# A change to a kernel

A Trainium2 kernel in raw Bass. Each change is traced through the code before it is run; then its result is given, and at the end why.

## The inputs

The reference program's inputs, by name, type and shape:

~~~text
x: float32 [100000, 128]
src: int32 [25000]
dst: int32 [25000]
edge_attr_4: float32 [25000, 4]
edge_attr_8: float32 [25000, 8]
edge_type_8: int32 [25000]
edge_weight: float32 [25000]
node_vec1: float32 [100000, 1]
node_vec1_n2: float32 [100000, 1]
L0_gnn_weight: float32 [128, 128]
L0_gnn_bias: float32 [128]
L1_gnn_W1: float32 [128, 128]
L1_gnn_b1: float32 [128]
L1_gnn_Wg: float32 [128, 128]
L1_gnn_att_src: float32 [1, 4, 32]
L1_gnn_att_dst: float32 [1, 4, 32]
L1_gnn_bias_g: float32 [128]
L1_gnn_W2: float32 [128, 128]
L1_gnn_b2: float32 [128]
L2_gnn_hyperedge_weight: float32 [20000]
L2_gnn_W: float32 [128, 128]
L2_gnn_b: float32 [128]
L3_gnn_w1_s: float32 [32, 32]
L3_gnn_w1_v: float32 [32, 32]
L3_gnn_Wfc1: float32 [8, 64]
L3_gnn_Wfc2: float32 [64, 128]
L3_gnn_w2_s: float32 [2, 32, 32]
L3_gnn_w2_v: float32 [2, 32, 32]
~~~

## The kernel

This version passes the check below. Parts that the changes do not touch are left out, as marked.

~~~python
import math
from contextlib import ExitStack
import concourse.bass as bass
from concourse import mybir
N, E, D = 100000, 25000, 128
M = 20000
H, C = 4, 32
MUL, NSC, HID = 32, 8, 64
P = 128
TILES = math.ceil(E / P)
EP = TILES * P
F = 256
LANES = EP // F
GROUP = 4
NG = TILES // GROUP
GE = GROUP * P
UNROLL = 4
ROW = 132
# ... lines 19 to 41 left out
class Group:
    def __init__(self, step, place):
        self.step, self.place = step, place
        self.g = step * UNROLL + place
        self.slot = place % 2
    def use(self, slots=2):
        return self.step * (UNROLL // slots) + self.place // slots
    def before(self, n=1):
        carry = -((self.place - n) // UNROLL)
        return Group(self.step - carry if carry else self.step, (self.place - n) % UNROLL)
    def after(self):
        return Group(self.step + 1, 0) if self.place == UNROLL - 1 else Group(self.step, self.place + 1)
    def from_(self, n):
        return not isinstance(self.g, int) or self.g >= n
def group(g):
    return Group(g // UNROLL, g % UNROLL)
class Slots:
# ... lines 59 to 65 left out
    def of(self, G):
# ... lines 67 to 74 left out
class Order:
    def __init__(self, eng, sem):
        self.eng, self.sem, self.base, self.off = eng, sem, 0, 0
    def done(self, ins):
        self.off += 1
        ins.then_inc(self.sem, 1)
        return self.off
    def need(self, at):
        self.eng.wait_ge(self.sem, self.base + at)
    def link(self, ins):
        self.need(self.done(ins))
def for_groups(eng, body, order=None):
# ... lines 87 to 95 left out
        for place in range(UNROLL):
# ... lines 97 to 100 left out
        order.base, order.off = 0, first + (NG // UNROLL - 1) * UNROLL * steady
    assert NG % UNROLL == 1
    body(group(NG - 1))
def build_gnn(nc, x, src, dst, edge_attr_4, edge_attr_8, edge_weight, node_vec1, node_vec1_n2,
# ... lines 105 to 113 left out
    he_dram = nc.dram_tensor("he", (EP, D), fp32).ap()
# ... lines 115 to 117 left out
    s2_dram = nc.dram_tensor("s2", (EP, D), fp32).ap()
    ctx = ExitStack()
    with ctx:
# ... lines 121 to 124 left out
        bank = [ctx.enter_context(nc.psum_tensor(f"bank{k}", [P, 512], fp32)) for k in range(8)]
        big = sb("big", [P, TILES * ROW])
        work = sb("work", [P, 14736])
# ... lines 128 to 132 left out
        key_col = {k: sb(f"key_{k}", [P, TILES]) for k in ("dst", "src")}
        last_col = sb("last_col", [P, TILES])
# ... lines 135 to 139 left out
        idx = {k: sb(f"idx_{k}", [P, TILES], i32)
# ... lines 141 to 143 left out
        pos = sb("pos", [P, F], i32)
# ... lines 145 to 195 left out
        vec = sem("vec_order")
# ... lines 197 to 224 left out
        def loop_sems(name, words):
            out = {}
            for w in words.split():
                out[w] = [sem(f"{name}_{w}{k}") for k in range(2)] if w.endswith("_") else sem(f"{name}_{w}")
            return out
# ... lines 230 to 239 stand in the diff
        h_stored = Slots([sem(f"h_stored{k}") for k in range(2)], [("GAT", 16)])
        h_in = Slots([sem(f"h_in{k}") for k in range(UNROLL)], [("GATSUM", 16)])
        d1_stored = Slots([sem(f"d1_stored{k}") for k in range(2)], [("GATSUM", 16)])
        s2_stored = Slots([sem(f"s2_stored{k}") for k in range(UNROLL)], [("HYPSUM", 16)])
        d1_in = Slots([sem(f"d1_in{k}") for k in range(2)], [("TP", 16)])
        hes_stored = Slots([sem(f"he_stored{k}") for k in range(2)], [("HYP", 16)])
        w_stored = Slots([sem(f"w_stored{k}") for k in range(2)], [("HYPSUM", 16)])
        w_in = Slots([sem(f"w_in{k}") for k in range(2)], [("TP", 16)])
        recs_in = Slots([sem(f"recs_in{k}") for k in range(UNROLL)], [("BY_DST", 64)])
        rows_in = Slots([sem(f"rows_in{k}") for k in range(UNROLL)],
                        [("BY_SRC", 64), ("GCN", 64), ("GAT", 128), ("HYP", 64), ("HYPSUM", 64), ("TP", 64)])
        added = Slots([sem(f"added{k}") for k in range(UNROLL)], [("GCN", 64), ("HYPSUM", 64), ("TP", 64)])
        flags_at = Slots([sem(f"flags_at{k}") for k in range(UNROLL)],
                         [("GCN", 16), ("GATSUM", 16), ("HYP", 16), ("HYPSUM", 16), ("TP", 16)])
        def ring(start, size, n=2, dt=fp32):
            out = [work[:, start + k * size:start + (k + 1) * size] for k in range(n)]
            return [o.bitcast(dt) for o in out] if dt != fp32 else out
# ... lines 257 to 259 left out
        in_r = ring(0, 512, UNROLL)
# ... lines 261 to 264 left out
        uT_r = ring(7536, 512)
        diag_r = ring(8560, 512)
        dl_r = ring(9584, GROUP * ROW)
        dl4h_r = dl_r + ring(2400, GROUP * ROW)
        z_r = ring(10640, 512)
        t1_r = ring(11664, 512)
        row_r = ring(12688, 512)
        wide_r = ring(6496, 1024, 1) + ring(8560, 1024, 1)
        x3_r = ring(6496, 512)
        d1_r = ring(13712, 512)
        dl, kp = work[0:LANES, 0:256], work[0:LANES, 256:512]
        jump_e, jump_o = work[0:LANES, 512:641], work[0:LANES, 644:773]
        step_e = [work[0:LANES, 6496 + k * 512:7008 + k * 512] for k in range(2)]
# ... lines 278 to 286 stand in the diff
        uT2_r = ring(7536, 1024)
        feat_r = ring(9584, 1024)
        t_t = work[:, 2912:3296]
        w_r = ring(11632, 1024)
        hT_s = work[:, 2400:2912]
        def t4(ap, c=128):
            return ap.rearrange("p (t c) -> p t c", c=c)
        def wide(ap, n=128):
# ... lines 295 to 297 left out
        def cols4(tile, G, width=4):
            return tile[:, bass.ds(G.g * width, width)] if not isinstance(G.g, int) else tile[:, G.g * width:(G.g + 1) * width]
        def at(ap, G, n):
# ... lines 301 to 313 left out
        def dense_chunk(eng, seq, i, q):
# ... lines 315 to 319 left out
            eng.tensor_tensor(d_[:, :, 0:D], d_[:, :, 0:D], over(wts["C"][:, :], CHUNK), ALU.add).then_inc(dense_sum[q], 1)
# ... lines 321 to 323 left out
        def load_flags(eng, G, which, S):
            if G.from_(UNROLL):
                eng.wait_ge(S["chained"], G.g - (UNROLL - 1))
            k = flags_dram[which]
            part = k[bass.ds(G.g * GE, GE)] if not isinstance(G.g, int) else k[G.g * GE:(G.g + 1) * GE]
            eng.dma_start(flag_r[G.place], part.partition_broadcast(P)).then_inc(flags_at.of(G), 16)
        @block.sync
        def _(sp):
# ... lines 332 to 337 left out
            for to, of in SMALL_LOADS:
                sp.dma_start(to, of).then_inc(weights_in, 16)
# ... lines 340 to 361 left out
            def load_chunk(i, q):
# ... lines 363 to 365 left out
                sp.dma_start(dense[q][:, :, 0:D], rows_at(lane_rows, i, q)).then_inc(dense_in[q], 16)
# ... lines 367 to 370 left out
            def step(i):
# ... lines 372 to 401 left out
            for_groups(sp, lambda G: load_flags(sp, G, "src", GCN))
# ... lines 403 to 421 left out
            def body(G):
                load_flags(sp, G, "dst", GATSUM)
                if G.from_(UNROLL):
                    sp.wait_ge(GATSUM["h"], G.g - (UNROLL - 1))
                sp.dma_start(in_r[G.place], at(h_dram, G, 512)).then_inc(h_in.of(G), 16)
                if G.from_(UNROLL):
                    store(G.before(UNROLL))
# ... lines 429 to 436 left out
            def body(G):
                load_flags(sp, G, "clip", HYP)
                if G.from_(3):
                    store(G.before(3))
# ... lines 441 to 452 left out
            def body(G):
                load_flags(sp, G, "src", HYPSUM)
                if G.from_(2):
                    store(G.before(2))
                    store_sums(G.before(2))
# ... lines 458 to 464 left out
            def body(G):
                load_flags(sp, G, "dst", TP)
                if G.from_(2):
                    sp.wait_ge(TP["kept"], G.g - 1)
                sp.dma_start(t4(d1_r[G.slot]), rows_of(d1_dram, G)).then_inc(d1_in.of(G), 16)
# ... lines 470 to 472 left out
        def _(pool):
# ... lines 474 to 487 left out
            def gathers(name, table_ap, of, free=None, columns=ROW, ring_=rows_r, done_before=0):
                def body(G):
                    if G.from_(UNROLL):
                        if free is None:
                            rows_in.wait(pool, name, G.before(UNROLL))
                        else:
                            pool.wait_ge(free, G.g + (done_before - UNROLL + 1))
                    for j, f in enumerate(of):
                        for t in range(GROUP):
# ... lines 497 to 499 left out
                            g_.indirect_dma_start(to, None, table_ap,
                                                  bass.IndirectOffsetOnAxis(ap=f[:, at_:at_ + 1], axis=0)
                                                  ).then_inc(of_rows(name).of(G), 16)
                return body
            def adds(name, of, ready, ring_=None):
                def body(G):
                    pool.wait_ge(ready, G.g + 1)
                    if G.from_(UNROLL):
                        added.wait(pool, name, G.before(UNROLL))
                    for k in range(GROUP):
                        at_ = G.g * GROUP + k
                        row = big[:, at_ * ROW:(at_ + 1) * ROW] if ring_ is None else ring_[G.place][:, k * ROW:(k + 1) * ROW]
                        g_.indirect_dma_start(table[:, :], bass.IndirectOffsetOnAxis(ap=of[:, at_:at_ + 1], axis=0),
                                              row, None, compute_op=ALU.add).then_inc(added.of(G), 16)
                return body
            def every_group(body):
                for g in range(NG):
                    body(group(g))
# ... lines 518 to 545 left out
            rows_in.wait_all(pool, "GCN")
            every_group(adds("GCN", idx["add_s"], GCN["kept"]))
            added.wait_all(pool, "GCN")
            stage_end(pool, 2)
            def body(G):
                if G.from_(UNROLL):
                    pool.wait_ge(GAT["taken"], G.g - (UNROLL - 1))
                for of, to in ((idx["src_d"], big[:, G.g * GROUP * ROW:(G.g + 1) * GROUP * ROW]), (idx["dst_d"], rows_r[G.place])):
                    for t in range(GROUP):
                        at_ = G.g * GROUP + t
                        g_.indirect_dma_start(to[:, t * ROW:(t + 1) * ROW], None, table,
                                              bass.IndirectOffsetOnAxis(ap=of[:, at_:at_ + 1], axis=0)
                                              ).then_inc(rows_in.of(G), 16)
# ... lines 559 to 562 left out
            every_group(gathers("HYP", d1_dram, [idx["run_d"]], HYP["taken"], D, in_r))
            stage_end(pool, 6)
            take = gathers("HYPSUM", he_dram, [idx["last_s"]], HYPSUM["turned"], D)
            add = adds("HYPSUM", idx["add_s"], HYPSUM["kept"], dl4h_r)
            def body(G):
                take(G)
                if G.from_(3):
                    add(G.before(3))
            every_group(body)
            for g in (NG - 3, NG - 2, NG - 1):
# ... lines 573 to 580 stand in the diff
        def _(pe):
            T = nc.tensor
            count = [0]
            def asked_next():
                count[0] += 1
                pe.wait_ge(asked, count[0])
            def flip_blocks(of, cols_of, n_in, width):
                for b in range(2):
                    last = T.transpose(bank[0][0:width, b * n_in:(b + 1) * n_in], cols_of(of, b), ident[0:n_in, 0:n_in])
# ... lines 590 to 592 left out
            def carries(n, row):
# ... lines 594 to 597 left out
                T.transpose(bank[1][0:LANES, 256:256 + n], row[0:n, :], ident[0:n, 0:n]).then_inc(answered, 1)
# ... lines 599 to 617 left out
            before = count[0]
# ... lines 619 to 625 left out
            with pe.If(unsorted < 1):
                pe.wait_ge(asked, count[0])
                pe.sem_inc(answered, count[0] - before)
# ... lines 629 to 653 left out
            def turn_tiles(G, S, of, out):
                if G.from_(2):
                    pe.wait_ge(S["chained"], G.g - 1)
# ... lines 657 to 659 left out
            def turn(G):
                pe.wait_ge(GCN["diag"], G.g + 1)
                pe.wait_ge(GCN["h"], G.g + 1)
                if G.from_(2):
                    pe.wait_ge(GCN["chained"], G.g - 1)
# ... lines 665 to 670 left out
                last.then_inc(GCN["turned"], 1)
            def delta(G):
                pe.wait_ge(GCN["chained"], G.g + 1)
                if G.from_(2):
                    pe.wait_ge(GCN["kept"], G.g - 1)
                for t in range(GROUP):
                    T.matmul(bank[4 + G.slot][:, t * P:(t + 1) * P], uT_r[G.slot][:, t * P:(t + 1) * P],
                             wts["W0"][:, :], start=True, stop=True)
                for t in range(GROUP):
                    last = T.matmul(bank[6 + G.slot][:, t:t + 1], row_r[G.slot][0:1, t * P:(t + 1) * P], one[0:1, 0:1],
                                    start=True, stop=True)
# ... lines 682 to 695 stand in the diff
                    T.matmul(o, step_e[G.slot][:, c], jump_e, start=True, stop=False)
                    last = T.matmul(o, step_o[G.slot][:, c], jump_o, start=False, stop=True)
                last.then_inc(MAPS["ranked"], 1)
            for_groups(pe, rank)
# ... lines 700 to 707 stand in the diff
            for_groups(pe, place)
            stage_end(pe, 2)
            def turn(G):
                pe.wait_ge(GAT["h"], G.g + 1)
                if G.from_(2):
# ... lines 713 to 717 left out
            def project(G):
                pe.wait_ge(GAT["hTs"], G.g + 1)
                if G.from_(2):
                    pe.wait_ge(GAT["kept"], G.g - 1)
# ... lines 722 to 732 left out
            def body(G):
                turn(G)
                if G.from_(1):
                    project(G.before())
# ... lines 737 to 758 left out
            def turn(G):
                pe.wait_ge(GATSUM["h"], G.g + 1)
                turn_tiles(G, GATSUM, h_r[G.slot], bank[G.slot]).then_inc(GATSUM["turned"], 1)
            def delta(G):
                pe.wait_ge(GATSUM["z"], G.g + 1)
                if G.from_(2):
                    pe.wait_ge(GATSUM["kept"], G.g - 1)
                for t in range(GROUP):
                    last = T.matmul(bank[4 + G.slot][:, t * P:(t + 1) * P], z_r[G.slot][:, t * P:(t + 1) * P],
                                    wts["W2T"][:, :], start=True, stop=True)
                last.then_inc(GATSUM["delta"], 1)
            def body(G):
                turn(G)
                if G.from_(2):
                    delta(G.before(2))
# ... lines 774 to 777 left out
            def turn(G):
                pe.wait_ge(HYP["h"], G.g + 1)
                turn_tiles(G, HYP, h_r[G.slot], bank[G.slot]).then_inc(HYP["turned"], 1)
            def back(G):
                pe.wait_ge(HYP["chained"], G.g + 1)
# ... lines 783 to 787 left out
            def body(G):
                turn(G)
                if G.from_(1):
                    back(G.before())
# ... lines 792 to 794 left out
            def turn(G):
                rows_in.wait(pe, "HYPSUM", G)
                turn_tiles(G, HYPSUM, rows_r[G.place], bank[G.slot]).then_inc(HYPSUM["turned"], 1)
            def delta(G):
                pe.wait_ge(HYPSUM["chained"], G.g + 1)
                if G.from_(1):
                    pe.wait_ge(HYPSUM["kept"], G.g)
                for t in range(GROUP):
                    last = T.matmul(bank[2][:, t * P:(t + 1) * P], uT_r[G.slot][:, t * P:(t + 1) * P],
                                    wts["L2T"][:, :], start=True, stop=True)
                last.then_inc(HYPSUM["delta"], 1)
            def net_in(G):
                pe.wait_ge(HYPSUM["at"], G.g + 1)
                for t in range(GROUP):
                    last = T.transpose(bank[3][0:NSC, t * P:(t + 1) * P], small[G.slot][:, t * NSC:(t + 1) * NSC], ident[:, :])
                last.then_inc(HYPSUM["atT"], 1)
            def net_mid(G):
                pe.wait_ge(HYPSUM["atTs"], G.g + 1)
                T.matmul(bank[5][0:HID, :], fc1[:, :], row_r[0][0:NSC, :], start=True, stop=True).then_inc(HYPSUM["fc"], 1)
            def net_out(G):
                pe.wait_ge(HYPSUM["fcs"], G.g + 1)
                if G.from_(1):
                    pe.wait_ge(HYPSUM["ws"], G.g)
                for t in range(GROUP):
# ... lines 819 to 824 stand in the diff
                net_mid(G)
# ... lines 826 to 831 stand in the diff
            def turn(G):
                pe.wait_ge(TP["h"], G.g + 1)
                if G.from_(1):
                    pe.wait_ge(TP["hTs"], G.g)
                for t in range(GROUP):
# ... lines 837 to 846 left out
            def turn_features(G):
                pe.wait_ge(TP["feat"], G.g + 1)
                if G.from_(2):
                    pe.wait_ge(TP["chained"], G.g - 1)
# ... lines 851 to 854 left out
                last.then_inc(TP["turned"], 1)
            def delta(G):
                pe.wait_ge(TP["chained"], G.g + 1)
                if G.from_(1):
                    pe.wait_ge(TP["kept"], G.g)
                for t in range(GROUP):
                    o = bank[7][:, t * P:(t + 1) * P]
                    T.matmul(o, uT2_r[G.slot][:, t * P:(t + 1) * P], wts["B2a"][:, :], start=True, stop=False)
                    last = T.matmul(o, uT2_r[G.slot][:, 512 + t * P:512 + (t + 1) * P], wts["B2b"][:, :], start=False, stop=True)
                last.then_inc(TP["delta"], 1)
            def body(G):
                turn(G)
                linear(G)
                if G.from_(1):
                    turn_features(G.before())
                if G.from_(2):
                    delta(G.before(2))
# ... lines 872 to 877 left out
        def _(act):
            S_ = nc.scalar
            act.wait_ge(pads_ready, 1)
            full, rest = E // F, E % F
            for to, of in ((src_i, src), (dst_i, dst)):
                act.dma_start(to[0:full, :], of[0:full * F].rearrange("(q f) -> q f", f=F)).then_inc(ids_in, 16)
                act.dma_start(to[full:full + 1, 0:rest], of[full * F:E].unsqueeze(0)).then_inc(ids_in, 16)
# ... lines 885 to 891 left out
            for to, of, c in ((at4_in, edge_attr_4, 4), (at8_in, edge_attr_8, 8)):
                act.dma_start(to[0:full, :], of[0:full * F, :].rearrange("(q f) c -> q (f c)", f=F)).then_inc(raw_in, 16)
# ... lines 894 to 898 left out
            def keep_records(name, to, n):
                def body(G):
                    of_rows(name).wait(act, name, G)
                    S_.copy(cols4(to, G, 4 * n).rearrange("p (t c) -> p t c", c=n),
                           rows_r[G.place][:, 0:4 * REC].rearrange("p (t c) -> p t c", c=REC)[:, :, 0:n]
                           ).then_inc(R["taken"], 1)
# ... lines 905 to 908 left out
            with act.If(unsorted < 1):
# ... lines 910 to 912 left out
                act.sem_inc(R["taken"], NG)
            def exchange_keys(which, n_keys, n_done):
                act.wait_ge(keys_ready, n_keys)
                k = keys_dram[which]
                act.dma_start(k[1:EP + 1].rearrange("(q f) -> q f", f=F), keyl).then_inc(keys_stored, 16)
                act.dma_start(k[0:1].unsqueeze(0), edge_mark[0:1, 0:1]).then_inc(keys_stored, 16)
                act.dma_start(k[EP + 1:EP + 2].unsqueeze(0), edge_mark[0:1, 1:2]).then_inc(keys_stored, 16)
                act.wait_ge(keys_stored, 48 * n_done)
            def neighbours(which, n):
                k = keys_dram[which]
                act.dma_start(prevl, k[0:EP].rearrange("(q f) -> q f", f=F)).then_inc(keys_in, 16)
                act.dma_start(nextl, k[2:EP + 2].rearrange("(q f) -> q f", f=F)).then_inc(keys_in, 16)
# ... lines 925 to 939 left out
            act.wait_ge(R["taken"], 2 * NG)
# ... lines 941 to 948 left out
            def norm(G, S, v, h, tiles, stat):
                act.wait_ge(S["norm"], G.g + 1)
                for t in range(tiles):
                    last = S_.activation(h[:, t * P:(t + 1) * P], v(t), ACT.Relu, bias=stat[:, 8 + t:9 + t],
                                        scale=stat[:, t:t + 1])
                last.then_inc(S["h"], 1)
            def keep(G):
                act.wait_ge(GCN["delta"], G.g + 1)
                to = cols4(big, G, GROUP * ROW).rearrange("p (t c) -> p t c", c=ROW)
                S_.copy(to[:, :, 0:D], t4(bank[4 + G.slot][:, :]))
                S_.copy(to[:, :, COL_DV], bank[6 + G.slot][:, 0:GROUP]).then_inc(GCN["kept"], 1)
            def weigh(G):
                w4 = cols4(rec_s, G, 16)
                for t in range(GROUP):
                    c = slice(t * P, (t + 1) * P)
                    last = S_.mul(diag_r[G.slot][:, c], ident[:, :], w4[:, 4 * t + R_W:4 * t + R_W + 1])
                last.then_inc(GCN["diag"], 1)
            def body(G):
                deviations(G, GCN, GROUP)
                if G.from_(2):
# ... lines 969 to 981 stand in the diff
                if G.from_(2):
                    h_stored.wait(act, "GAT", G.before(2))
                S_.copy(hst_r[G.slot], bank[4 + G.slot][:, :]).then_inc(GAT["kept"], 1)
            def body(G):
                deviations(G, GAT, W8)
                if G.from_(2):
                    act.wait_ge(GAT["hT"], G.g - 1)
                norm(G, GAT, lambda t: v8[G.slot][:, t * P:(t + 1) * P], h8[G.slot], W8, small[G.slot])
                if G.from_(2):
                    keep(G.before(2))
                act.wait_ge(GAT["hT"], G.g + 1)
                for k in range(2):
                    last = S_.copy(hT8[G.slot][:, k * 512:(k + 1) * 512], bank[2 * G.slot + k][:, :])
                last.then_inc(GAT["hTs"], 1)
# ... lines 996 to 998 left out
            act.wait_ge(GAT["kept"], NG)
            stage_end(act, 3)
            act.dma_start(keyl, keys_dram["dst"][1:EP + 1].rearrange("(q f) -> q f", f=F)).then_inc(keys_in, 16)
            act.dma_start(prevl, keys_dram["dst"][0:EP].rearrange("(q f) -> q f", f=F)).then_inc(keys_in, 16)
            act.dma_start(nextl, keys_dram["dst"][2:EP + 2].rearrange("(q f) -> q f", f=F)).then_inc(keys_in, 16)
# ... lines 1004 to 1006 left out
            S_.activation(alb, alb, ACT.Exp).then_inc(exp_done, 1)
            act.wait_ge(exp_done, 1)
            stage_end(act, 4)
            def biased(G):
                act.wait_ge(GATSUM["chained"], G.g + 1)
                if G.from_(2):
                    act.wait_ge(GATSUM["z"], G.g - 1)
                S_.activation(t1_r[G.slot], uT_r[G.slot], ACT.Identity, bias=cols[:, 1:2]).then_inc(GATSUM["biased"], 1)
            def keep(G):
                act.wait_ge(GATSUM["delta"], G.g + 1)
                if G.from_(2):
                    d1_stored.wait(act, "GATSUM", G.before(2))
                S_.copy(dl_r[G.slot][:, 0:512], bank[4 + G.slot][:, :]).then_inc(GATSUM["kept"], 1)
            def body(G):
                if G.from_(1):
                    biased(G.before())
                if G.from_(2):
                    keep(G.before(2))
# ... lines 1025 to 1029 left out
            S_.activation(wt_col[:, :], wt_col[:, :], ACT.Sqrt).then_inc(roots, 1)
            stage_end(act, 5)
            def keep(G):
                act.wait_ge(HYP["he"], G.g + 1)
                if G.from_(2):
                    hes_stored.wait(act, "HYP", G.before(2))
                s4 = cols4(hsc_col, G)
                for t in range(GROUP):
                    last = S_.mul(dl_r[G.slot][:, t * P:(t + 1) * P], bank[4 + G.slot][:, t * P:(t + 1) * P], s4[:, t:t + 1])
                last.then_inc(HYP["hes"], 1)
            def body(G):
                deviations(G, HYP, GROUP)
                if G.from_(2):
                    act.wait_ge(HYP["turned"], G.g - 1)
                norm(G, HYP, lambda t: cols4(big, G, GROUP * ROW)[:, t * ROW:t * ROW + D], h_r[G.slot], GROUP, small[G.slot])
                if G.from_(2):
                    keep(G.before(2))
# ... lines 1047 to 1050 left out
            def keep(G):
                act.wait_ge(HYPSUM["delta"], G.g + 1)
                if G.from_(UNROLL):
                    added.wait(act, "HYPSUM", G.before(UNROLL))
                    s2_stored.wait(act, "HYPSUM", G.before(UNROLL))
                s4 = cols4(dvis_s, G)
                for t in range(GROUP):
                    last = S_.mul(dl4h_r[G.place][:, t * ROW:t * ROW + D], bank[2][:, t * P:(t + 1) * P], s4[:, t:t + 1])
                last.then_inc(HYPSUM["kept"], 1)
# ... lines 1060 to 1100 left out
        def _(dve):
            V = nc.vector
            order = Order(dve, vec)
            link, done, need = order.link, order.done, order.need
# ... lines 1105 to 1124 left out
            def to_int(ap):
                return ap.bitcast(i32)
            def turn_signs(k):
                of, by = (pos[:, :], 30) if k == 0 else (gray, 31 - k)
                link(V.tensor_scalar(flip, of, by, SIGN, ALU.logical_shift_left, ALU.bitwise_and))
                link(V.tensor_tensor(to_int(sort_b[0]), to_int(sort_b[0]), flip, ALU.bitwise_xor))
            def step(bufs, b, dist, ask_pe=False):
# ... lines 1132 to 1134 left out
                ins = V.tensor_tensor(y_[:, :, 1, :], x_[:, :, 0, :], x_[:, :, 1, :], ALU.max)
# ... lines 1136 to 1299 left out
            def meanwhile(k):
# ... lines 1301 to 1319 left out
                V.tensor_copy(rec3[:, :, R_LAST].rearrange("p (q b) -> p b q", b=2),
                              bank[0][:, 0:TILES].rearrange("p (b q) -> p b q", b=2)).then_inc(recs_ready, 1)
# ... lines 1322 to 1337 left out
            to_cols(V.tensor_copy(fa, keyl), key_col["src"][:, :])
            dve.wait_ge(R["taken"], 2 * NG)
# ... lines 1340 to 1343 left out
            def variances(G, S, tiles):
                plain(dve)
                s = small[G.slot]
                for t in range(tiles):
                    ins = V.bn_aggr(s[:, 80 + 2 * t:82 + 2 * t], s[:, 16 + 6 * t:22 + 6 * t])
                    if t < tiles - 1:
                        done(ins)
                ins.then_inc(S["var"], 1)
# ... lines 1352 to 1357 left out
            def scales(G, S, tiles):
# ... lines 1359 to 1361 left out
                V.scalar_tensor_tensor(s[:, 8:8 + tiles], s[:, 80:80 + 2 * tiles:2], -1.0, s[:, 0:tiles],
                                       ALU.mult, ALU.mult).then_inc(S["norm"], 1)
# ... lines 1364 to 1366 left out
            def chain(G, S, name, banks, ring_, free):
                flags_at.wait(dve, name, G)
                dve.wait_ge(S["turned"], G.g + 1)
                if G.from_(2):
                    dve.wait_ge(S[free], G.g - 1)
                if G.from_(1):
                    dve.wait_ge(S["chained"], G.g)
                for k, b in enumerate(banks):
                    o = 512 * k
                    ins = run_scan(G, ring_[G.slot][:, o:o + 512], ring_[1 - G.slot][:, o + 511:o + 512], b[:, :])
                ins.then_inc(S["chained"], 1)
            V.memset(kp, 0.0).then_inc(lanes_free, 1)
            def front(G):
                rows_in.wait(dve, "GCN", G)
                r = cols4(big, G, GROUP * ROW).rearrange("p (t c) -> p t c", c=ROW)
                if G.from_(2):
                    dve.wait_ge(GCN["turned"], G.g - 1)
                done(V.tensor_tensor(t4(v_r[G.slot]), r[:, :, 0:D], over(wts["C"][:, :], GROUP), ALU.subtract))
                done(V.tensor_copy(small[G.slot][:, 64:68], r[:, :, COL_HW]))
                need(order.off)
                done(V.tensor_copy(r[:, :, D:COL_DV], wide(zero_col[:, :].broadcast_to([P, GROUP]), 3)))
                statistics(G, GCN, lambda t: v_r[G.slot][:, t * P:(t + 1) * P], GROUP)
            def chains(G):
                flags_at.wait(dve, "GCN", G)
                dve.wait_ge(GCN["turned"], G.g + 1)
                if G.from_(2):
                    dve.wait_ge(GCN["delta"], G.g - 1)
                if G.from_(1):
                    dve.wait_ge(GCN["chained"], G.g)
                run_scan(G, row_r[G.slot][0:1, :], row_r[1 - G.slot][0:1, 511:512], bank[2 + G.slot][0:1, :], slice(0, 1))
# ... lines 1397 to 1406 stand in the diff
                            1.0, None, ALU.max).then_inc(roots, 1)
            dve.wait_ge(roots, 2)
            link(V.reciprocal(dvis_s[:, :], dvis_s[:, :]))
            dve.wait_ge(lanes_in, 32)
            done(V.tensor_tensor(jump_e[:, 0:P], dl[:, 0:P], kp[:, 0:P], ALU.subtract))
            done(V.tensor_tensor(jump_o[:, 0:P], dl[:, P:F], dl[:, 0:P], ALU.subtract))
            done(V.memset(jump_e[:, P:P + 1], 1.0))
            link(V.memset(jump_o[:, P:P + 1], 1.0))
            link(V.tensor_scalar(to_int(tmp_c), idx["e_s"][:, :], P - 1, None, ALU.bitwise_and))
# ... lines 1416 to 1423 stand in the diff
                    dve.wait_ge(MAPS["ranked"], G.g - 1)
                done(V.tensor_scalar(step_e[G.slot], flag_r[G.place][0:LANES, :], dl[:, 0:1], None, ALU.is_ge))
                V.tensor_scalar(step_o[G.slot], flag_r[G.place][0:LANES, :], dl[:, P:P + 1], None, ALU.is_ge
                                ).then_inc(MAPS["step"], 1)
# ... lines 1428 to 1438 stand in the diff
                        done(ins)
                ins.then_inc(MAPS["counted"], 1)
            def body(G):
                steps(G)
                if G.from_(1):
                    counts(G.before())
            for_groups(dve, body, order)
# ... lines 1446 to 1475 stand in the diff
                done(V.tensor_tensor(small[G.slot][:, 112:128], bank[6 + G.slot][:, 0:16], att_c[:, :], ALU.add))
                need(order.off)
                V.scalar_tensor_tensor(cols4(al, G, 16), small[G.slot][:, 112:128], 0.2, small[G.slot][:, 112:128],
                                       ALU.mult, ALU.max).then_inc(GAT["logits"], 1)
            def body(G):
# ... lines 1481 to 1483 left out
                rs = cols4(big, G, GROUP * ROW).rearrange("p (t c) -> p t c", c=ROW)
                rd = rows_r[G.place].rearrange("p (t c) -> p t c", c=ROW)
                done(V.tensor_tensor(t4(v8[G.slot])[:, 0:GROUP], rs[:, :, 0:D], over(wts["K1"][:, :], GROUP), ALU.subtract))
                need(order.off)
# ... lines 1488 to 1490 left out
                V.tensor_copy(cols4(sc_d, G, 16).rearrange("p (t c) -> p t c", c=4), rd[:, :, D:ROW]
                              ).then_inc(GAT["taken"], 1)
# ... lines 1493 to 1534 left out
            def front(G):
                if G.from_(2):
                    dve.wait_ge(GATSUM["turned"], G.g - 1)
# ... lines 1538 to 1542 left out
            def leaky(G):
                dve.wait_ge(GATSUM["biased"], G.g + 1)
                if G.from_(2):
                    dve.wait_ge(GATSUM["delta"], G.g - 1)
# ... lines 1547 to 1549 left out
            def body(G):
                front(G)
                if G.from_(2):
                    leaky(G.before(2))
                if G.from_(1):
                    chain(G.before(), GATSUM, "GATSUM", [bank[1 - G.slot]], uT_r, "biased")
# ... lines 1556 to 1570 left out
            def front(G):
                rows_in.wait(dve, "HYP", G)
                r = cols4(big, G, GROUP * ROW).rearrange("p (t c) -> p t c", c=ROW)[:, :, 0:D]
                V.tensor_tensor(r, r, t4(in_r[G.place]), ALU.add).then_inc(HYP["taken"], 1)
                dve.wait_ge(HYP["taken"], G.g + 1)
                plain(dve)
                statistics(G, HYP, lambda t: cols4(big, G, GROUP * ROW)[:, t * ROW:t * ROW + D], GROUP)
            def scale(G):
# ... lines 1579 to 1582 left out
                V.scalar_tensor_tensor(s[:, 8:8 + GROUP], s[:, 80:80 + 2 * GROUP:2], -1.0, s[:, 0:GROUP],
                                       ALU.mult, ALU.mult).then_inc(HYP["norm"], 1)
            def body(G):
                front(G)
                if G.from_(1):
                    chain(G.before(), HYP, "HYP", [bank[1 - G.slot]], uT_r, "he")
                scale(G)
# ... lines 1590 to 1594 left out
            def widen(G):
                dve.wait_ge(HYPSUM["ws"], G.g + 1)
                if G.from_(2):
                    w_stored.wait(dve, "HYPSUM", G.before(2))
                w = t4(t1_r[G.slot]).rearrange("p t (k c) -> p t k c", c=MUL)
                to = wide_r[G.slot].rearrange("p (t k c) -> p t k c", t=GROUP, c=MUL)
                y = cols4(rec, G, GROUP * REC).rearrange("p (t c) -> p t c", c=REC)
                def times(k_to, n, w_, y_):
                    return V.tensor_tensor(to[:, :, k_to:k_to + n, :], w_.broadcast_to([P, GROUP, n, MUL]),
                                           y[:, :, R_A4 + y_:R_A4 + y_ + n].unsqueeze(3).broadcast_to([P, GROUP, n, MUL]),
                                           ALU.mult)
                done(times(0, 1, w[:, :, 0:1, :], 0))
# ... lines 1607 to 1616 stand in the diff
                rows_in.wait(dve, "TP", G)
                if G.from_(2):
                    dve.wait_ge(TP["h"], G.g - 1)
                r = cols4(big, G, GROUP * ROW).rearrange("p (t c) -> p t c", c=ROW)
                V.tensor_tensor(t4(x3_r[G.slot]), t4(in_r[G.place]), over(wts["K2"][:, :], GROUP), ALU.add
                                ).then_inc(TP["taken"], 1)
                dve.wait_ge(TP["taken"], G.g + 1)
                done(V.tensor_tensor(t4(x3_r[G.slot]), t4(x3_r[G.slot]), r[:, :, 0:D], ALU.add))
                need(order.off)
                statistics(G, TP, lambda t: x3_r[G.slot][:, t * P:(t + 1) * P], GROUP)
                scales(G, TP, GROUP)
            def features(G):
# ... lines 1629 to 1640 left out
                V.tensor_tensor(f[:, :, 0:4, :], e_[:, :, 0:32].unsqueeze(2).broadcast_to([P, GROUP, 4, MUL]),
                                w[:, :, 0:4, :], ALU.mult).then_inc(TP["feat"], 1)
            def chain2(G):
                chain(G, TP, "TP", [bank[3 + 2 * G.slot], bank[4 + 2 * G.slot]], uT2_r, "delta")
            def keep(G):
                dve.wait_ge(TP["delta"], G.g + 1)
# ... lines 1647 to 1649 left out
                for t in range(GROUP):
                    c = slice(t * P, (t + 1) * P)
                    ins = V.scalar_tensor_tensor(to[:, t * ROW:t * ROW + D], bank[7][:, c], b4[:, 4 * t + 1:4 * t + 2],
# ... lines 1653 to 1656 left out
                ins.then_inc(TP["kept"], 1)
            def body(G):
                front(G)
                if G.from_(1):
                    features(G.before())
                if G.from_(2):
                    chain2(G.before(2))
                if G.from_(3):
                    keep(G.before(3))
# ... lines 1666 to 1695 left out
~~~

## The check

Each version is built for the chip and then run in the instruction-level simulator with its race detector on. The run must end, and the outputs must be finite and agree with the reference within bounds. A version can fail by a data race, a semaphore race, a deadlock, NaN or inf, wrong values, a read of memory that it has not written, or a refusal by the build. The simulator fills memory that was never written with NaN and refuses most reads of bytes that still belong to an earlier tile.

## Change 1, to the kernel above

~~~diff
--- before.py
+++ after.py
@@ -230,10 +230,10 @@
         R = loop_sems("rec", "taken")
         GCN = loop_sems("gcn", "var dev norm h diag turned chained delta kept")
         GAT = loop_sems("gat", "var dev taken norm h hT hTs hh kept logits")
-        MAPS = loop_sems("maps", "step ranked counted onehot placed")
+        MAPS = loop_sems("maps", "step ranked counted signed onehot placed")
         GATSUM = loop_sems("gatsum", "h turned chained biased z delta kept")
         HYP = loop_sems("hyp", "var dev taken norm h turned chained he hes")
-        HYPSUM = loop_sems("hypsum", "turned chained delta kept at atT atTs fc fcs w ws wide")
+        HYPSUM = loop_sems("hypsum", "onehot placed turned chained delta kept at atT atTs fc fcs w ws wide")
         TP = loop_sems("tp", "taken var dev norm h hT hTs e feat turned chained delta kept")
         lanes_free, lanes_in = sem("lanes_free"), sem("lanes_in")
         keys_at = Slots([sem(f"keys_at{k}") for k in range(UNROLL)], [("MAPS", 16)])
@@ -278,9 +278,11 @@
         step_o = [work[0:LANES, 9584 + k * 512:10096 + k * 512] for k in range(2)]
         junk = ring(1024, 128, 8)
         iota_f = work[:, 10880:11136]
-        n_le, n_eq, n_blk, row_f, col_f, run_f, tmp_c = (work[:, 11136 + k * TILES:11136 + (k + 1) * TILES] for k in range(7))
-        place_r = ring(2400, GROUP * 2 * TILES)
+        n_sign, n_eq, n_blk, row_f, col_f, run_f, tmp_c = (work[:, 11136 + k * TILES:11136 + (k + 1) * TILES] for k in range(7))
+        place_r = ring(2400, GROUP * TILES)
         hot_r = ring(5536, 512)
+        place_s, hot_s = work[:, 3456:3456 + GROUP * TILES], work[:, 13712:14224]
+        iota_s, row_s, col_s = work[:, 4240:4240 + TILES], work[:, 13200:13200 + TILES], work[:, 13396:13396 + TILES]
         v8 = ring(2400, 1024)
         h8 = ring(4448, 1024)
         hT8 = ring(6496, 1024)
@@ -573,8 +575,16 @@
                 add(group(g))
             added.wait_all(pool, "HYPSUM")
             stage_end(pool, 7)
-            every_group(gathers("TP", s2_dram, [idx["sum_s"]], TP["taken"], D, in_r))
-            every_group(adds("TP", idx["add_d"], TP["kept"]))
+            take = gathers("TP", s2_dram, [idx["sum_s"]], TP["taken"], D, in_r)
+            add = adds("TP", idx["add_d"], TP["kept"])
+            late = 6
+            def body(G):
+                take(G)
+                if G.from_(late):
+                    add(group(G.g - late))
+            every_group(body)
+            for g in range(NG - late, NG):
+                add(group(g))
             added.wait_all(pool, "TP")
             stage_end(pool, 8)
         @block.tensor
@@ -682,14 +692,16 @@
                 last.then_inc(GCN["delta"], 1)
             def body(G):
                 turn(G)
-                if G.from_(1):
-                    delta(G.before())
+                if G.from_(2):
+                    delta(G.before(2))
             for_groups(pe, body)
+            delta(group(NG - 2))
             delta(group(NG - 1))
             def rank(G):
                 pe.wait_ge(MAPS["step"], G.g + 1)
                 if G.from_(2):
                     pe.wait_ge(MAPS["counted"], G.g - 1)
+                    pe.wait_ge(MAPS["signed"], G.g - 1)
                 for t in range(GROUP):
                     c = slice(t * P, (t + 1) * P)
                     o = bank[2 * G.slot + t // 2][:, t % 2 * F:t % 2 * F + P + 1]
@@ -700,8 +712,8 @@
             def place(G):
                 pe.wait_ge(MAPS["onehot"], G.g + 1)
                 for t in range(GROUP):
-                    last = T.matmul(bank[4][:, 0:2 * TILES], hot_r[G.slot][:, t * P:(t + 1) * P],
-                                    place_r[G.slot][:, t * 2 * TILES:(t + 1) * 2 * TILES],
+                    last = T.matmul(bank[4][:, 0:TILES], hot_r[G.slot][:, t * P:(t + 1) * P],
+                                    place_r[G.slot][:, t * TILES:(t + 1) * TILES],
                                     start=isinstance(G.g, int) and G.g == 0 and t == 0,
                                     stop=isinstance(G.g, int) and G.g == NG - 1 and t == GROUP - 1)
                 last.then_inc(MAPS["placed"], 1)
@@ -819,6 +831,13 @@
                     last = T.matmul(bank[6][:, t * P:(t + 1) * P], z_r[0][0:HID, t * P:(t + 1) * P], fc2[:, :],
                                     start=True, stop=True)
                 last.then_inc(HYPSUM["w"], 1)
+            def place(G):
+                pe.wait_ge(HYPSUM["onehot"], G.g + 1)
+                for t in range(GROUP):
+                    last = T.matmul(bank[7][:, 0:TILES], hot_s[:, t * P:(t + 1) * P], place_s[:, t * TILES:(t + 1) * TILES],
+                                    start=isinstance(G.g, int) and G.g == 0 and t == 0,
+                                    stop=isinstance(G.g, int) and G.g == NG - 1 and t == GROUP - 1)
+                last.then_inc(HYPSUM["placed"], 1)
             def body(G):
                 net_in(G)
                 turn(G)
@@ -826,6 +845,7 @@
                 if G.from_(1):
                     delta(G.before())
                 net_out(G)
+                place(G)
             for_groups(pe, body)
             delta(group(NG - 1))
             stage_end(pe, 7)
@@ -969,13 +989,23 @@
                     act.wait_ge(GCN["turned"], G.g - 1)
                 weigh(G)
                 norm(G, GCN, lambda t: v_r[G.slot][:, t * P:(t + 1) * P], h_r[G.slot], GROUP, small[G.slot])
-                if G.from_(2):
-                    keep(G.before(2))
+                if G.from_(3):
+                    keep(G.before(3))
             for_groups(act, body)
+            keep(group(NG - 3))
             keep(group(NG - 2))
             keep(group(NG - 1))
             act.wait_ge(roots, 1)
             S_.activation(dvis_s[:, :], dvis_s[:, :], ACT.Sqrt).then_inc(roots, 1)
+            def signs(G):
+                act.wait_ge(MAPS["ranked"], G.g + 1)
+                key, s = cols4(key_col["src"], G), cols4(n_sign, G)
+                for t in range(GROUP):
+                    last = S_.activation(junk[4 + t], bank[2 * G.slot + t // 2][:, t % 2 * F:t % 2 * F + P], ACT.Sign,
+                                        bias=key[:, t:t + 1], scale=-1.0, accum_out=s[:, t:t + 1])
+                last.then_inc(MAPS["signed"], 1)
+            for_groups(act, signs)
+            act.wait_ge(MAPS["signed"], NG)
             stage_end(act, 2)
             def keep(G):
                 act.wait_ge(GAT["hh"], G.g + 1)
@@ -1397,10 +1427,11 @@
                 run_scan(G, uT_r[G.slot], uT_r[1 - G.slot][:, 511:512], bank[G.slot][:, :]).then_inc(GCN["chained"], 1)
             def body(G):
                 front(G)
-                if G.from_(1):
-                    chains(G.before())
+                if G.from_(2):
+                    chains(G.before(2))
                 scales(G, GCN, GROUP)
             for_groups(dve, body, order)
+            chains(group(NG - 2))
             chains(group(NG - 1))
             dve.wait_ge(GCN["kept"], NG)
             V.tensor_scalar(dvis_s[:, :], big[:, :].rearrange("p (t c) -> p t c", c=ROW)[:, :, COL_DV],
@@ -1416,8 +1447,8 @@
             link(V.tensor_copy(row_f, to_int(tmp_c)))
             link(V.tensor_scalar(to_int(tmp_c), idx["e_s"][:, :], 7, None, ALU.logical_shift_right))
             link(V.tensor_copy(col_f, to_int(tmp_c)))
-            link(V.tensor_scalar(to_int(n_le), pos[:, 0:TILES], F - 1, None, ALU.bitwise_and))
-            link(V.tensor_copy(iota_f[:, 0:TILES], to_int(n_le)))
+            link(V.tensor_scalar(to_int(n_eq), pos[:, 0:TILES], F - 1, None, ALU.bitwise_and))
+            link(V.tensor_copy(iota_f[:, 0:TILES], to_int(n_eq)))
             def steps(G):
                 keys_at.wait(dve, "MAPS", G)
                 if G.from_(2):
@@ -1428,11 +1459,10 @@
             def counts(G):
                 dve.wait_ge(MAPS["ranked"], G.g + 1)
                 need(order.off)
-                key, le, eq, blk = (cols4(c, G) for c in (key_col["src"], n_le, n_eq, n_blk))
+                key, eq, blk = (cols4(c, G) for c in (key_col["src"], n_eq, n_blk))
                 for t in range(GROUP):
                     w = bank[2 * G.slot + t // 2][:, t % 2 * F:t % 2 * F + P]
-                    for k, (c, op) in enumerate(((le, ALU.is_le), (eq, ALU.is_equal))):
-                        done(V.tensor_scalar(junk[2 * t + k], w, key[:, t:t + 1], None, op, ALU.add, accum_out=c[:, t:t + 1]))
+                    done(V.tensor_scalar(junk[t], w, key[:, t:t + 1], None, ALU.is_equal, ALU.add, accum_out=eq[:, t:t + 1]))
                 for k in range(2):
                     ins = V.tensor_copy(blk[:, 2 * k:2 * k + 2], bank[2 * G.slot + k][:, P:2 * F:F])
                     if k == 0:
@@ -1446,30 +1476,31 @@
             counts(group(NG - 1))
             dve.wait_ge(MAPS["counted"], NG)
             need(order.off)
-            link(V.tensor_scalar(run_f, n_blk, float(P), float(-P - 1 - EP), ALU.mult, ALU.add))
-            link(V.tensor_tensor(run_f, run_f, n_le, ALU.add))
+            dve.wait_ge(MAPS["signed"], NG)
+            link(V.tensor_tensor(n_sign, n_sign, n_eq, ALU.add))
+            link(V.tensor_scalar(n_sign, n_sign, 0.5, float(P // 2 - P - 1 - EP), ALU.mult, ALU.add))
+            link(V.scalar_tensor_tensor(run_f, n_blk, float(P), n_sign, ALU.mult, ALU.add))
             link(V.tensor_tensor(n_eq, n_eq, n_blk, ALU.min))
             link(V.tensor_scalar(n_eq, n_eq, 1.0, None, ALU.min))
             link(V.tensor_tensor(run_f, run_f, n_eq, ALU.mult))
             link(V.tensor_scalar(run_f, run_f, float(EP), None, ALU.add))
+            def onehot(G, hot, place, iota, row_c, col_c, of_c):
+                row, col, of = (cols4(c, G) for c in (row_c, col_c, of_c))
+                for t in range(GROUP):
+                    done(V.tensor_scalar(hot[:, t * P:(t + 1) * P], iota[:, 0:P], row[:, t:t + 1], None, ALU.is_equal))
+                    ins = V.tensor_scalar(place[:, t * TILES:(t + 1) * TILES], iota[:, 0:TILES], col[:, t:t + 1], of[:, t:t + 1],
+                                          ALU.is_equal, ALU.mult)
+                    if t < GROUP - 1:
+                        done(ins)
+                need(order.off)
+                return ins
             def onehots(G):
                 if G.from_(2):
                     dve.wait_ge(MAPS["placed"], G.g - 1)
-                row, col, of = cols4(row_f, G), cols4(col_f, G), [cols4(c, G) for c in (last_col, run_f)]
-                for t in range(GROUP):
-                    done(V.tensor_scalar(hot_r[G.slot][:, t * P:(t + 1) * P], iota_f[:, 0:P], row[:, t:t + 1], None, ALU.is_equal))
-                    for k in range(2):
-                        o = (2 * t + k) * TILES
-                        ins = V.tensor_scalar(place_r[G.slot][:, o:o + TILES], iota_f[:, 0:TILES], col[:, t:t + 1],
-                                              of[k][:, t:t + 1], ALU.is_equal, ALU.mult)
-                        if t < GROUP - 1 or k == 0:
-                            done(ins)
-                need(order.off)
-                ins.then_inc(MAPS["onehot"], 1)
+                onehot(G, hot_r[G.slot], place_r[G.slot], iota_f, row_f, col_f, run_f).then_inc(MAPS["onehot"], 1)
             for_groups(dve, onehots, order)
             dve.wait_ge(MAPS["placed"], NG)
-            link(V.tensor_copy(idx["sum_s"][:, :], bank[4][:, 0:TILES]))
-            link(V.tensor_copy(idx["run_d"][:, :], bank[4][:, TILES:2 * TILES]))
+            link(V.tensor_copy(idx["run_d"][:, :], bank[4][:, 0:TILES]))
             stage_end(dve, 2)
             def logits(G):
                 dve.wait_ge(GAT["hh"], G.g + 1)
@@ -1607,10 +1638,21 @@
                 done(times(1, 3, w[:, :, 1:2, :], 1))
                 done(times(4, 1, w[:, :, 2:3, :], 0))
                 times(5, 3, w[:, :, 3:4, :], 1).then_inc(HYPSUM["wide"], 1)
+            link(V.tensor_scalar(to_int(place_s[:, 0:TILES]), pos[:, 0:TILES], F - 1, None, ALU.bitwise_and))
+            link(V.tensor_copy(iota_s, to_int(place_s[:, 0:TILES])))
+            link(V.tensor_scalar(to_int(place_s[:, 0:TILES]), idx["e_s"][:, :], P - 1, None, ALU.bitwise_and))
+            link(V.tensor_copy(row_s, to_int(place_s[:, 0:TILES])))
+            link(V.tensor_scalar(to_int(place_s[:, 0:TILES]), idx["e_s"][:, :], 7, None, ALU.logical_shift_right))
+            link(V.tensor_copy(col_s, to_int(place_s[:, 0:TILES])))
             def body(G):
                 chain(G, HYPSUM, "HYPSUM", [bank[G.slot]], uT_r, "delta")
                 widen(G)
+                if G.from_(1):
+                    dve.wait_ge(HYPSUM["placed"], G.g)
+                onehot(G, hot_s, place_s, iota_s, row_s, col_s, last_col).then_inc(HYPSUM["onehot"], 1)
             for_groups(dve, body, order)
+            dve.wait_ge(HYPSUM["placed"], NG)
+            link(V.tensor_copy(idx["sum_s"][:, :], bank[7][:, 0:TILES]))
             link(V.memset(big[:, :].rearrange("p (t c) -> p t c", c=ROW)[:, :, D:ROW], 0.0))
             stage_end(dve, 7)
             def front(G):
~~~

### Trace

**1. Hunks in order.**
- Semaphores: MAPS gains `signed`; HYPSUM gains `onehot`, `placed`.
- Views: `n_le` becomes `n_sign`. `place_r` halves to 2×784 words. `place_s`, `hot_s`, `iota_s`, `row_s`, `col_s` are new.
- Pool, TP: gathers and table adds interleave, adds six groups late.
- PE, GCN: `delta` lags two groups, with one more tail call.
- PE, MAPS: `rank` also waits for `signed`; `place` writes 196 columns of bank 4.
- PE, HYPSUM: new `place` into bank 7.
- ACT: GCN `keep` lags three groups; new `signs` loop reads banks 0..3.
- DVE: GCN `chains` lags two; `counts` keeps only equality; the run formula changes; the one-hot helper is shared; `sum_s` is now made in HYPSUM.

**2. Constants.** TILES = 196, EP = 25088, LANES = 98, NG = 49, GE = 512. NG % 4 = 1, as asserted.

**3. Do the new views overlap live data?** `place_s` is 3456..4240, `iota_s` 4240..4436, `row_s` 13200..13396, `col_s` 13396..13592, `hot_s` 13712..14224. In HYPSUM, `dl4h_r` holds 9584..10640 and 2400..3456, ending where `place_s` begins. `row_r[0]` ends at 13200, and the printed HYPSUM code uses only `row_r[0]`. `t1_r` ends at 12688. `wide_r` holds 6496..7520 and 8560..9584. `hot_s` is `d1_r[0]`, loaded only in the TP body. The bases of `rows_r`, `flag_r`, `h_r` and `small` are left out. No printed view collides.

**4. GCN with longer lags, middle group G = 10.** DVE runs front(10), chains(8), scales(10). chains(8) waits `turned` >= 9 and `delta` >= 7. delta(6) is in PE body 8, after turn(8). It needs `chained` >= 7 (DVE body 8) and `kept` >= 5, which is keep(4), in ACT body 7. turn(10) waits `chained` >= 9, thus chains(8), which precedes scales(10) on DVE. ACT keep(7) waits `delta` >= 8, which is PE body 9. The graph advances.

First trips: bodies 0 and 1 run no chain, and turn(0), turn(1) have no `chained` wait. Body 2 runs chains(0), which turn(2) needs at `chained` >= 1. Tail: chains(47), chains(48); delta(47), delta(48); keep(46), keep(47), keep(48). Nothing is skipped. delta(48) waits `kept` >= 47, given by keep(46).

**5. GCN buffer reuse.** chains(G) overwrites `uT_r` and `row_r` after `delta` >= G-1, so delta(G-2) has read that slot. Banks `slot` and `2 + slot` are rewritten by turn(G) after chains(G-2). Flags use four places, and `load_flags` waits `chained` >= G-3, hence chains(G-4). Two extra groups of lag fit.

**6. Is the sign formula right?** ACT sums sign(key - w) over 128 columns: lt - gt. Adding eq gives 2·le - 128. Half of that plus `P // 2 - P - 1 - EP` is le - 128 - 1 - EP; adding 128·`n_blk` gives the old value. The sum uses `n_eq` before the `min` lines alter it. All are exact integers in fp32, and lt - gt + eq is even.

**7. Who orders `n_sign` and its banks?** `signs` waits `ranked` >= G+1. `rank` at G waits both `counted` and `signed` >= G-1 before rewriting banks 2·slot and 2·slot+1, so both readers of G-2 have finished. DVE waits `signed` >= 49 before using `n_sign`. Its former integer scratch use moved to `n_eq`, linked before any count. ACT may read PSUM and write fp32 SBUF, so the operands are legal.

**8. Can ACT and DVE touch one bank together?** Both signs(G) and counts(G) start on `ranked` >= G+1 and read the same two banks, with nothing between them. The Trainium skill's PSUM page says two engines reading one bank and quadrant at once raise a collision on the chip, reads included. No data changes, so an ordinary read/write race check has no conflicting pair here. Whether the simulator's check counts read against read is not shown. This stays open as a risk.

**9. The scrap outputs.** ACT uses `junk[4..7]`, 1536..2048, and DVE uses `junk[0..3]`, 1024..1536: disjoint. Across groups ACT rewrites `junk[4 + t]` with no wait on its own `signed`. At G = 5, `ranked` >= 6 implies only signs(3) finished, not signs(4). DVE has `need(order.off)` for its part. The skill calls the ACT queue strict FIFO, and nobody reads the scrap, so values are safe. A detector that demands a wait for same-engine write after write would object. That is a second open risk.

**10. MAPS placement.** Each matmul writes bank 4 columns 0:196 from a 196-wide slice; four slices fill 784 words. One start at g = 0, t = 0 covers all these columns and four quadrants; the rest accumulate. `run_d` reads 0:196 after `placed` >= 49.

**11. HYPSUM bank 7.** Printed HYPSUM matmuls and transposes use banks 0, 1, 2, 3, 5 and 6. Bank 7 has one start and 195 adds, so no other zero region reaches it. `sum_s` is read out after `placed` >= 49 and before `stage_end(dve, 7)`; its printed user, the TP gather, follows `stage_end(pool, 7)`. `last_col`, `pos` and `e_s` are separate tiles where shown. Their last rewrite is not fully printed.

**12. HYPSUM hand-offs, G = 0, 5, 48.** At 0 there is no `placed` wait; each setup conversion is linked before onehot. At 5, `placed` >= 5 means place(4) is done, so the single `hot_s` and `place_s` are free. PE place(5) waits `onehot` >= 6, after widen(5), which needs ws(5). net_out(5) is issued before place(5). chain(6) needs turn(6), after place(5), whose one-hot DVE has already issued. delta(5) in PE body 6 needs chain(5), already done. At 48 the last place gives 49. ACT's body is left out; if ws(G) needed PE body G+1 this would close a cycle, and no printed line says so.

**13. TP on the Pool queue, G = 10.** take(10) waits `taken` >= 7; add(4) waits `kept` >= 5. keep(4) lies in DVE body 7, whose rows came from take(7), already issued; delta(4) is in PE body 6. No cycle. Gathers read `s2_dram` and adds write `table`; the adds' source rows in `big` belong to group 4, already kept. First add is at G = 6; tail 43..48. All 49 are issued, and `added.wait` still keeps four places apart.

**14. Vector order counts.** The helper makes seven `done` calls and leaves the last placement for `onehot`, the same number in each HYPSUM body. The last instruction's increment follows the others on the FIFO DVE queue.

**15. Weighing.** Lags, tails, formula and placement hold in the printed lines. The riskiest new access is ACT's read of banks 0..3; reuse is closed by `pe.wait_ge(MAPS["signed"], G.g - 1)`, but its coincidence with DVE's reads is not closed. That and the scrap rewrite would both surface as B. Next is a hidden ACT order giving D. The forecast leans towards a pass, with B the main alternative.

Verdict before the run: it passes the check (chance of passing: 60 in 100).

### Result

The version failed with a data race.

~~~text
PsumBankConflict: PSUM bank conflict (core 0): DVE READ(bank0) and the earlier Activation READ(bank0) both use PSUM bank 0, partitions 0-31, and nothing orders them: the earlier instruction is Activation instruction #619 and engine DVE is only synchronized with Activation instructions through #617.
Prior Instruction I-10430 : ACT Activation out=[dt.float32@work_set+1664:[[14736, 128], [1, 128]], dt.float32@work_set+11137:[[14736, 128], [1, 1]]] in=[dt.float32@bank0_set+256:[[512, 128], [1, 128]], dt.float32@key_src_set+1:[[196, 128], [1, 1]], -1, 0] func=ActivationFunctionType.Sign 
Current Instruction I-13621 : DVE TensorScalarPtr wait:S[vec_order]>=1233 out=[dt.float32@work_set+1024:[[14736, 128], [1, 128]], dt.float32@work_set+11332:[[14736, 128], [1, 1]]] in=[dt.float32@bank0_set:[[512, 128], [1, 128]], dt.float32@key_src_set:[[196, 128], [1, 1]]] op0=AluOpType.is_equal reverse0=False op1=AluOpType.add reverse1=False apply_transpose=False is_tensor_scalar_addr=False is_scalar_tensor_tensor=False is_tensor_tensor_scan=False negate_second_output=False  update:S[vec_order]++1
~~~

## Trying a fix

Step 8 found it: ACT #619 is the second `Sign` of signs(0), DVE's TensorScalarPtr the first of counts(0), both reading bank 0. `counts` must wait for `signed`. Step 9's unordered `junk[4 + t]` rewrite is the same omission within ACT, so `signs` waits too.

~~~diff
--- before.py
+++ after.py
@@ -1000,4 +1000,6 @@
             def signs(G):
                 act.wait_ge(MAPS["ranked"], G.g + 1)
+                if G.from_(1):
+                    act.wait_ge(MAPS["signed"], G.g)
                 key, s = cols4(key_col["src"], G), cols4(n_sign, G)
                 for t in range(GROUP):
@@ -1460,4 +1462,5 @@
                 dve.wait_ge(MAPS["ranked"], G.g + 1)
                 need(order.off)
+                dve.wait_ge(MAPS["signed"], G.g + 1)
                 key, eq, blk = (cols4(c, G) for c in (key_col["src"], n_eq, n_blk))
                 for t in range(GROUP):
~~~

counts(G) now starts after signs(G), and rank(G+2) still waits for counts(G), so banks 0 to 3 have one user at a time. signs(G) waits only for `ranked` and its own previous group, never for counts(G), so no cycle arises. The counts are G+1 and G, reaching 49 and 48. Remaining risks lie later: HYPSUM's views, left-out ACT order and the interleaved TP queue, none of which this run reached. Chance of passing: 77 in 100.

The patched version passed the check.

The run confirms that the two waits together pass the check; the patched version was not run on a chip. The wait in `counts` cures the read conflict. It gives up overlap of `signs(G)` with `counts(G)`, while readers of different groups may still overlap in different banks. It makes PE's `signed` wait redundant. The wait inside `signs` was not tested alone, so its need is not proven. The message names only a conflict between two engines, so the run does not bear out the try's "the same omission within ACT".

## Why change 1 failed

The check applies the bank rule of the Trainium skill's PSUM page to reads as well: two engines may not use one bank and quadrant unordered, even when neither writes. Before the change DVE was the only reader in this loop, and PE's wait on `counted` ordered its rewrite. On a chip, coinciding reads raise `PSUM_COLLISION` with status 1004, and colliding readers mostly get wrong data.

The trace in hindsight. Step 8 found the exact pair, then weakened it with "No data changes, so an ordinary read/write race check has no conflicting pair here". That treats a bank conflict as a byte conflict, and on a chip the data that colliding readers receive does change. The check fails a version for a data race, and the result reports this conflict as one. Two identical `ranked` waits, with neither engine waiting for the other, were enough to make this the main forecast. Step 15 called the coincidence not closed and still leaned to a pass.

Step 9's second suspicion did not surface before the stop. The patched version adds `act.wait_ge(MAPS["signed"], G.g)`, so whether the check would have objected to the scrap rewrite remains unknown. Step 9's count at G = 5 is right. The counts in steps 6, 11 and 14 also recount correctly. Step 5 ends with "Two extra groups of lag fit", but the diff delays `chains`, `delta` and `keep` by one group each.

To carry over. When a change lets a second engine use a PSUM bank and quadrant, check that the accesses of every two engines there, reads included, are ordered with each other, and not only that all readers finish before PE rewrites it.
